# A change to a kernel

A Trainium2 kernel in raw Bass. Each change is traced through the code before it is run; then its result is given, and at the end why.

## The inputs

The reference program's inputs, by name, type and shape:

~~~text
x: float32 [3125, 128]
src: int32 [103125]
dst: int32 [103125]
edge_attr_32: float32 [103125, 32]
L0_gnn_W_msg: float32 [128, 128]
L0_gnn_b_msg: float32 [128]
L0_gnn_W_att: float32 [256, 1]
L0_gnn_b_att: float32 [1]
L0_gnn_W_ih: float32 [384, 128]
L0_gnn_b_ih: float32 [384]
L0_gnn_W_hh: float32 [384, 128]
L0_gnn_b_hh: float32 [384]
L0_gnn_gamma: float32 [128]
L0_gnn_beta: float32 [128]
L2_gnn_W_self: float32 [128, 128]
L2_gnn_b_self: float32 [128]
L2_gnn_W1: float32 [128, 128]
L2_gnn_gamma1: float32 [128]
L2_gnn_beta1: float32 [128]
L2_gnn_rm1: float32 [128]
L2_gnn_rv1: float32 [128]
L2_gnn_W2: float32 [128, 128]
L2_gnn_gamma2: float32 [128]
L2_gnn_beta2: float32 [128]
L2_gnn_rm2: float32 [128]
L2_gnn_rv2: float32 [128]
L3_gnn_W_l: float32 [128, 128]
L3_gnn_W_r: float32 [128, 128]
L3_gnn_W_e: float32 [32, 128]
L3_gnn_att: float32 [8, 16]
L3_gnn_bias: float32 [128]
L3_gnn_ln1_g: float32 [128]
L3_gnn_ln1_b: float32 [128]
L3_gnn_ln2_g: float32 [128]
L3_gnn_ln2_b: float32 [128]
L3_gnn_W1: float32 [128, 256]
L3_gnn_b1: float32 [256]
L3_gnn_W2: float32 [256, 128]
L3_gnn_b2: float32 [128]
~~~

## The kernel

This version passes the check below. Parts that the changes do not touch are left out, as marked.

~~~python
from contextlib import ExitStack
import concourse.bass as bass
from concourse import mybir
F32 = mybir.dt.float32
F16 = mybir.dt.float16
BF16 = mybir.dt.bfloat16
I32 = mybir.dt.int32
I16 = mybir.dt.int16
ALU = mybir.AluOpType
ACT = mybir.ActivationFunctionType
AX = mybir.AxisListType
ENGINE = mybir.EngineType
P = 128
D = 128
# ... lines 15 to 21 stand in the diff
DENOM_EPS = 1e-16
NONE = -3.0e38
BANKS = 8
# ... lines 25 to 34 left out
        self.last = n_nodes - (self.nb - 1) * P
# ... lines 36 to 50 left out
        self.groups = -(-(self.pairs + self.nb - 1) // 2)
# ... lines 52 to 56 left out
        self.sem, self.base, self.n = sem, base, 0
    def up(self, step=1):
        self.n += step
        return self.sem, step
    def at(self, value):
        return self.base + value
# ... lines 63 to 65 left out
        self.psum = ctx.enter_context(nc.psum_tensor("psum", [P, 8, 512], F32))
        self.bank = [self.psum[:, i, :] for i in range(8)]
# ... lines 68 to 70 left out
    def sb(self, scope, name, shape, dt=F32, side="left"):
        self.names += 1
        return scope.enter_context(self.nc.sbuf_tensor(f"{name}_{self.names}", shape, dt, side=side))
    def dram(self, name, shape, dt=F32):
        return self.nc.dram_tensor(name, shape, dt, kind="Internal").ap()
    def flag(self, name, gathers=False):
        if self.free[gathers]:
            sem, base = self.free[gathers].pop()
        else:
            self.names += 1
            sem, base = self.ctx.enter_context(self.nc.semaphore(f"{name}_{self.names}")), 0
        self.held.append((gathers, Signal(sem, base)))
        return self.held[-1][1]
# ... lines 84 to 98 left out
    def __init__(self, k, engine, row, n, top, at_once=8):
        self.k, self.engine, self.row, self.n, self.top, self.at_once = k, engine, row, n, top, at_once
# ... lines 101 to 106 left out
    def at(self, i):
        if i % self.at_once == 0:
            self.fill(i + self.at_once)
        return self.ready.pop(i)
# ... lines 111 to 115 left out
        self.k, self.last, self.every, self.src_table, self.dst_table = k, last, every, src_table, dst_table
# ... lines 117 to 168 left out
class CountTables:
    KEEP = 16
# ... lines 171 to 174 left out
        def sb(name, shape, dt=F32):
            return k.sb(scope, name, shape, dt, "right")
# ... lines 177 to 185 left out
        self.last = s.tiles - (self.kb - 1) * P
        self.cuts = [(lo, min(n, lo + 397)) for lo in range(0, n, 397)]
        kb, tiles = self.kb, s.tiles
        def sb(name, shape, dt=F32):
            return k.sb(scope, name, shape, dt)
# ... lines 191 to 198 left out
        self.before = sb("before", [P, kb, n], F16)
# ... lines 200 to 214 left out
    def sync(self, e):
        io, kb, last, tiles = self.k.io, self.kb, self.last, self.k.s.tiles
        full = (kb - 1) * P
# ... lines 218 to 235 left out
        for lo in range(0, n, tiles):
# ... lines 237 to 262 left out
        for j, (what, op) in enumerate(((P - 1, ALU.bitwise_and), (7, ALU.logical_shift_right))):
# ... lines 264 to 275 left out
        for to, of in ((self.lows, self.iota), (self.keys, self.far)):
            e.tensor_copy(to[:, :, :], of[:, :].rearrange("p (n o) -> p n o", o=1)
                               .to_broadcast([P, of.shape[1], 2])).then_inc(*v.up())
        for c, (lo, hi) in enumerate(self.cuts):
# ... lines 280 to 308 left out
        for to, more in ((self.clear, 1), (self.pair, PAIRS - 1)):
# ... lines 310 to 326 left out
        s, kb, bank = self.k.s, self.kb, self.k.bank
        e.wait_ge(self.before_ready.sem, self.before_ready.at(2))
        e.wait_ge(self.v.sem, self.v.at(1))
        for c, (lo, hi) in enumerate(self.cuts):
# ... lines 331 to 346 left out
        for c, (lo, hi) in enumerate(self.cuts):
# ... lines 348 to 352 left out
    k.ident = k.sb(k.ctx, "ident", [P, P])
# ... lines 354 to 356 left out
        def sb(name, shape, dt=F32):
            return k.sb(scope, name, shape, dt)
        src_pairs, dst_pairs = (io[x].rearrange("(g k) e -> g (k e)", k=2) for x in ("src_rows", "dst_rows"))
        groups = Path(k, scope, "e", io["dst_last"], 2, src_pairs, dst_pairs, 7, s.nb, 2 * s.padded)
# ... lines 361 to 366 left out
        k.e_rows = k.dram("e_rows", (3, steps))
# ... lines 368 to 372 left out
        e_first = sb("first", [P, en])
# ... lines 374 to 505 left out
    def __init__(self, k, scope, x, scale=1.0, room=None):
        self.k, self.x, self.scale = k, x, scale
# ... lines 508 to 546 left out
        self.k, self.x, self.mv, self.scale = k, x, mv, 1.0
# ... lines 548 to 554 left out
    s, full = k.s, (k.s.nb - 1) * P
# ... lines 556 to 559 left out
    keep, ring, cols = c.KEEP, 3, s.nb * s.w
# ... lines 561 to 564 left out
        def sb(name, shape, dt=F32):
            return k.sb(scope, name, shape, dt)
# ... lines 567 to 676 left out
        for to, what in ((self.msg[:, 0:D], io["L0_gnn_W_msg"]), (self.msg[:, D:D + 1], io["L0_gnn_W_att"][0:D, :]),
                         (self.dst[:, :], io["L0_gnn_W_att"][D:2 * D, :]),
                         (self.b_msg[:, :], io["L0_gnn_b_msg"].partition_broadcast(P)),
                         (self.b_att[:, :], io["L0_gnn_b_att"].partition_broadcast(P))):
# ... lines 681 to 684 left out
    ring, parts = 3, 4
# ... lines 686 to 688 left out
        def sb(name, shape, dt=F32):
            return k.sb(scope, name, shape, dt)
# ... lines 691 to 697 left out
        sigmoid, weighted, summed, summed_out = (k.flag(x) for x in ("sigmoid", "weighted", "summed", "summed_out"))
# ... lines 699 to 794 left out
        for to, what in ((self.ih[:, :], io["L0_gnn_W_ih_t"]), (self.hh[:, :], io["L0_gnn_W_hh_t"]),
                         (cols[:, 0:3], io["L0_gnn_b_ih_t"]), (cols[:, 3:6], io["L0_gnn_b_hh_t"]),
                         (cols[:, 6:7], self.k.column("L0_gnn_gamma")), (cols[:, 7:8], self.k.column("L0_gnn_beta"))):
# ... lines 798 to 806 left out
    new = nodes[:, :, :].rearrange("p b f -> p (b f)")
# ... lines 808 to 810 left out
        def sb(name, shape, dt=F32):
            return k.sb(scope, name, shape, dt)
# ... lines 813 to 913 left out
        self.scale, self.shift, self.rows = (k.sb(scope, x, [P, D]) for x in ("mix_scale", "mix_shift", "mix_rows"))
# ... lines 915 to 918 left out
    new = nodes[:, :, :].rearrange("p b f -> p (b f)")
    old = ht[:, :].rearrange("p (b f) -> p b f", f=D)
    groups = BlockGroups(s).all
    with ExitStack() as scope:
        def sb(name, shape, dt=F32):
            return k.sb(scope, name, shape, dt)
# ... lines 925 to 1049 left out
def hop(k, e, counts, halves, hopped, freed, first, start=0):
# ... lines 1051 to 1097 left out
def layer1(k, x, rdeg, counts, first, second, norm, mlp):
# ... lines 1099 to 1101 left out
    groups = BlockGroups(s).all
    by_row = k.io["edge_t"].rearrange("i r e -> r i e")
    with ExitStack() as scope:
        def sb(name, shape, dt=F32):
            return k.sb(scope, name, shape, dt)
# ... lines 1107 to 1121 left out
        with k.nc.Block() as block:
# ... lines 1123 to 1147 left out
            def _(e):
# ... lines 1149 to 1163 left out
                for n in range(3):
# ... lines 1165 to 1167 left out
                    for b in range(s.nb):
# ... lines 1169 to 1177 left out
                        e.activation(tmp[0:r, q % 4, 0, :], k.bank[q % 8][0:r, D:2 * D], ACT.Copy,
                                              scale=rdeg[0:r, b:b + 1]).then_inc(*lower.up())
# ... lines 1180 to 1247 left out
        def sb(name, shape):
            return k.sb(self.passing, name, shape, F32, "right")
# ... lines 1250 to 1264 left out
        for to, what in ((self.att[:, :], io["att_row"].partition_broadcast(P)),
                         (self.raw[:, 0, :], io["L3_gnn_W_l"]), (self.raw[:, 1, :], io["L3_gnn_W_r"]),
                         (self.cols[:, 0:1], k.column("L3_gnn_ln1_g")), (self.cols[:, 1:2], k.column("L3_gnn_ln1_b")),
                         (self.cols[:, 2:3], k.column("att_row"))):
# ... lines 1269 to 1272 left out
        for g, (lo, hi) in enumerate(groups):
# ... lines 1274 to 1286 left out
        last = v.n
# ... lines 1288 to 1290 left out
        for g, (lo, hi) in enumerate(groups):
# ... lines 1292 to 1305 left out
def layer2(k, x, rdeg, counts, halves, norm, mlp, ahead):
    s = k.s
    groups = BlockGroups(s).all
# ... lines 1309 to 1311 left out
    with ExitStack() as scope:
        def sb(name, shape, dt=F32):
            return k.sb(scope, name, shape, dt)
# ... lines 1315 to 1324 left out
        back, added, moments = k.flag("turned_back"), k.flag("added"), k.flag("moments")
# ... lines 1326 to 1328 left out
        with k.nc.Block() as block:
# ... lines 1330 to 1397 left out
            def _(e):
                for t in range(s.nb + 4):
                    if t < s.nb:
# ... lines 1401 to 1405 left out
                        e.activation(tmp[0:r, t % 3, 0, :], k.bank[t % NEXT][0:r, D:2 * D], ACT.Copy,
                                              scale=rdeg[0:r, t:t + 1]).then_inc(*lower.up())
                    for g, (lo, hi) in enumerate(groups):
                        n = cols_of(g)
                        if t == hi + 1:
# ... lines 1411 to 1413 left out
                            e.activation(mid[:, 0:n], first_bank[:, 0:n], ACT.Relu, bias=fac[:, 0, 1:2],
                                                 scale=fac[:, 0, 0:1]).then_inc(*relu.up())
# ... lines 1416 to 1418 left out
                            e.activation(out[:, 0:n], own_bank[:, 0:n], ACT.Identity, bias=fac[:, 1, 1:2],
                                                scale=1.0 / F16_SCALE).then_inc(*own.up())
# ... lines 1421 to 1474 left out
class EdgeTables:
    def __init__(self, k, scope, rows, over):
        s, steps = k.s, 2 * k.s.padded
        self.k, self.steps = k, steps
        self.first = over - -(-2 * steps // (4 * ROW))
        self.by_pair = rows[0:1, self.first:over, :].rearrange("o g f -> o (g f)")[:, 0:2 * steps].rearrange(
            "o (a n v) -> o a n v", a=2, v=2)
        def sb(name, shape, dt=F32):
            return k.sb(scope, name, shape, dt)
# ... lines 1484 to 1490 stand in the diff
        self.here = 16 * (9 + len(self.plan) - self.even)
    def sync(self, e):
        k, steps = self.k, self.steps
        io = k.io
        for to, what in ((self.src[:, :], k.e_src), (self.place[:, :], io["c_step"]), (self.rel[:, :], k.e_rel),
                         (self.regs[:, :, :], k.e_regs[:, 0:steps].rearrange("(o a) n -> o a n", o=1)),
                         (self.iota[:, :], io["c_iota"].partition_broadcast(P)),
                         (self.by_pair[:, :, :, :], k.e_rows[0:2, 0:steps].rearrange("(o a) (n v) -> o a n v", o=1, v=2)),
                         *((self.firsts[:, b.i:b.i + 1], k.e_rows[2, 2 * b.first:2 * b.first + 1].partition_broadcast(HEADS))
                           for b in self.plan[self.even:]),
# ... lines 1501 to 1507 stand in the diff
    part = 5
    first = max(hi for lo, hi in BlockGroups(s).all if hi + 7 < s.nb + 3)
    late = s.nb - first
    assert 0 < late <= 5 and first >= 18
    k.xl = k.dram("x_l", (s.n, ROW))
    h, raw, att, cols, inner = ahead.h, ahead.raw, ahead.att, ahead.cols, ahead.inner
    with ExitStack() as scope:
        def sb(name, shape, dt=F32):
            return k.sb(scope, name, shape, dt)
# ... lines 1517 to 1524 left out
        both = raw[:, 0:2, :].rearrange("p j f -> p (j f)")
        with k.nc.Block() as block:
            @block.sync
            def _(e):
                tables.sync(e)
                for lo in range(0, s.nb, part):
                    hi = min(lo + part, s.nb)
                    full = min(hi, s.nb - 1)
                    e.wait_ge(kept.sem, kept.at(hi))
                    e.dma_start(k.xl[lo * P:full * P, :].rearrange("(b l) f -> l b f", l=P),
                                                 xl[:, lo:full, :]).then_inc(*tables.stored.up(16))
                    if hi == s.nb:
                        e.dma_start(k.xl[full * P:s.n, :], xl[0:s.last, full, :]).then_inc(*tables.stored.up(16))
# ... lines 1538 to 1543 left out
            def _(e):
# ... lines 1545 to 1547 left out
                for b in range(s.nb + 3):
# ... lines 1549 to 1552 left out
                    if 5 <= b < 5 + late:
                        q = first + b - 5
                        e.activation(h[:, q, :], x[:, q, :], ACT.Relu, bias=ahead.outer[:, 1, q:q + 1],
                                                        scale=ahead.outer[:, 0, q:q + 1]).then_inc(*ahead.rows_done.up())
# ... lines 1557 to 1559 left out
                    if b < s.nb:
                        if b == first:
                            e.wait_ge(ahead.inner_factors.sem, ahead.inner_factors.at(1))
                        e.activation(rows[:, b, :], h[:, b, :], ACT.Identity, bias=inner[:, 1, b:b + 1],
                                                  scale=inner[:, 0, b:b + 1]).then_inc(*rows_done.up())
# ... lines 1565 to 1587 left out
            def _(e):
# ... lines 1589 to 1595 left out
                e.tensor_scalar(k.att_heads[:, LINES - HEADS:LINES], head_of[:, :], cols[:, 2:3], None, ALU.mult).then_inc(*v.up())
                for b in range(s.nb + 2):
# ... lines 1598 to 1605 left out
                    if b == 3:
                        e.wait_ge(ahead.outer_root.sem, ahead.outer_root.at(1))
                        ahead.factors_of(e, v, ahead.outer, norm.mv, first, s.nb).then_inc(*ahead.outer_factors.up())
# ... lines 1609 to 1617 left out
                    if b == 15:
                        e.wait_ge(ahead.inner_root.sem, ahead.inner_root.at(1))
                        ahead.factors_of(e, v, inner, ahead.mv, first, s.nb).then_inc(*ahead.inner_factors.up())
                    if b == 3:
                        e.tensor_copy(k.att[:, :], att[:, :]).then_inc(*v.up())
# ... lines 1623 to 1629 stand in the diff
        self.xr, self.parts = xr, k.sb(scope, "x_r_parts", [P, s.nb, 3, D], BF16)
        self.rest = rest.rearrange("p (b f) -> p b f", f=D)
    def split(self, e, c, done):
        at, rest = slice(5 * c, 5 * c + 5), self.rest
# ... lines 1634 to 1639 left out
        e.tensor_tensor(rest[:, :, :], self.xr[:, at, :], part[0], ALU.subtract).then_inc(*done.up())
        t = done.n
        e.wait_ge(done.sem, done.at(t))
        e.tensor_copy(part[1], rest[:, :, :]).then_inc(*done.up())
        t = done.n
        e.wait_ge(done.sem, done.at(t))
        e.tensor_tensor(part[2], rest[:, :, :], part[1], ALU.subtract).then_inc(*done.up())
# ... lines 1647 to 1651 left out
        self.first = RING - places
# ... lines 1653 to 1655 left out
        self.z = flat[:, (s.nb + 1) * ROW:size]
class Batch:
    def __init__(self, i, first, n):
# ... lines 1659 to 1668 stand in the diff
        first += n
    return found
def schedule(plan, groups, lag, late):
    slots, u = [], 0
    while u < groups:
        t, due = len(slots), []
        while u < groups and len(due) < (2 if t >= late else 1) and t >= lag:
            if next(b for b in plan if b.first <= u < b.over).over + 6 > t:
                break
            due.append(u)
            u += 1
        slots.append(due)
    return slots
# ... lines 1682 to 1688 stand in the diff
    assert s.nb % 5 == 0
# ... lines 1690 to 1696 stand in the diff
    def batch_at(t, piece):
        return next((b for b in plan if b.over + piece == t), None)
# ... lines 1699 to 1705 stand in the diff
        return 2 * (u + 1) + sum(b.first <= u for b in plan)
    def new_rows(b):
        return 16 * 2 * sum(a.two == b.two and a.i <= b.i for a in plan)
    with ExitStack() as scope:
        def sb(name, shape, dt=F32):
            return k.sb(scope, name, shape, dt)
        src, regs, place, iota, rel = tables.src, tables.regs, tables.place, tables.iota, tables.rel
        by_pair, firsts, rows2, loaded = tables.by_pair, tables.firsts, tables.rows2, tables.loaded
        edges = sb("edges", [DE, edge_slots, 4 * P])
# ... lines 1715 to 1723 stand in the diff
        ones = sb("ones", [1, scaled])
        both, near_hot = sb("both", [P, deep, 4, wide]), sb("node_hot", [P, deep, 4, P])
# ... lines 1726 to 1731 left out
        hots, products, joined, sloped, leaky, alphas = (k.flag(q) for q in (
            "hots", "logit_products", "joined", "sloped", "leaky", "alphas"))
        trials, lines_here, lines_kept, chained = (k.flag(q) for q in (
# ... lines 1735 to 1746 stand in the diff
        def lap(g):
            return 16 * (g // slots + 1)
        def edge_lap(g):
            return 2 * 16 * (g // edge_slots + 1)
        def bank_of(b):
            return k.bank[2 + b.two]
        def alphas_of(b):
            return bank_of(b)[0:b.lines, :]
        def by_head(j, b):
# ... lines 1756 to 1764 stand in the diff
                e.wait_ge(loaded.sem, loaded.at(here))
                pair = Registers(k, ENGINE.SP, regs[0:1, 0, :], 2 * groups, s.pairs)
# ... lines 1767 to 1769 left out
                def fetch(g):
                    r, r2, old = g % slots, g % slots // 2, g - slots
                    two = pair.at(2 * g), pair.at(2 * g + 1)
                    if g >= edge_slots:
                        e.wait_ge(products.sem, products.at(g - edge_slots + 1))
                    for j, at in enumerate(two):
                        e.dma_start(edges[:, g % edge_slots, j * 2 * P:(j + 1) * 2 * P].rearrange("d (t e) -> d t e", t=2),
                                    rows_of_pair(at)).then_inc(*edge_here[g % edge_slots].up(16))
# ... lines 1778 to 1782 left out
                for g in range(groups):
                    b = batch_at(g, -1)
                    if b:
                        if b.i >= 2:
                            e.wait_ge(less.sem, less.at(3 * (b.i - 1)))
                        for j in range(2):
                            e.dma_start(new[0:b.lines, b.two, j, :], by_head(j, b)).then_inc(*new_here[b.two].up(16))
# ... lines 1790 to 1792 left out
                e.dma_start(xr[:, 0:s.nb - 1, :], k.xl[0:full, :].rearrange("(b l) f -> l b f", l=P)).then_inc(*own_here.up(16))
                e.dma_start(xr[0:s.last, s.nb - 1, :], k.xl[full:s.n, :]).then_inc(*own_here.up(16))
                e.wait_ge(own_here.sem, own_here.at(32))
            @block.gpsimd
            def _(e):
                e.wait_ge(loaded.sem, loaded.at(here))
                e.wait_ge(tables.stored.sem, tables.stored.at(tables.stored.n))
                for g in range(groups):
# ... lines 1801 to 1805 left out
                    if g >= slots:
                        e.wait_ge(joined.sem, joined.at(g - slots + 1))
                    if g >= ring:
                        e.wait_ge(weighted.sem, weighted.at(g - ring + 1))
                    for j in range(4):
                        at = 4 * g + j
                        e.indirect_dma_start(
                            rows[:, g % ring, j * ROW:(j + 1) * ROW], None, k.xl,
                            bass.IndirectOffsetOnAxis(ap=src[:, at:at + 1], axis=0)).then_inc(*got[r].up(16))
# ... lines 1815 to 1828 stand in the diff
                            e.matmul(z[:, half], row_parts.parts[:, bass.ds(blocks[j], 1), q, :].rearrange("p o f -> p (o f)"),
                                     hot[:, two, half], start=j + q == 0, stop=False)
# ... lines 1831 to 1841 stand in the diff
                    c = g - b.first
# ... lines 1843 to 1876 stand in the diff
                        i = begun[u].i
                        e.wait_ge(spread.sem, spread.at(3 * i + 3))
# ... lines 1879 to 1884 left out
                    e.wait_ge(filled.sem, filled.at(u + 1))
                    e.wait_ge(weighted.sem, weighted.at(u + 1))
# ... lines 1887 to 1907 left out
            def _(e):
                def keep_ends(b):
                    if b.i:
                        e.wait_ge(chained.sem, chained.at(4 * b.i))
                    for j in range(2):
                        to, mark = line[:, j, :, 1:b.n + 1], fresh[:, j, :, 1:b.n + 1]
                        if j:
                            to, mark = to[:, :, ::-1], mark[:, :, ::-1]
# ... lines 1916 to 1948 stand in the diff
                        e.activation(apart[:, u % 2, j, :], iota[:, :], ACT.Abs,
                                            bias=rel[:, 4 * u + j:4 * u + j + 1], scale=-1.0).then_inc(*far.up())
                    e.wait_ge(far.sem, far.at(far.n))
                    e.activation(near_hot[:, at, 0:mine, :], apart[:, u % 2, 0:mine, :], ACT.Relu,
                                               bias=1.0, scale=-1.0).then_inc(*hot_scalar.up())
                e.wait_ge(loaded.sem, loaded.at(here))
                e.wait_ge(ready.sem, ready.at(1))
                for t in range(len(due)):
# ... lines 1957 to 1965 stand in the diff
                        slope(t)
                    b = batch_at(t, 4)
# ... lines 1968 to 1970 left out
            def _(e):
                e.memset(acc[:, :, :], 0.0).then_inc(*v.up())
                e.memset(ones[:, :], 1.0).then_inc(*v.up())
                e.memset(line[:, :, :, 0], NONE).then_inc(*v.up())
                e.memset(fresh[:, :, :, 0], NONE).then_inc(*v.up())
# ... lines 1976 to 1978 left out
                e.tensor_copy(mask[:, 0:D].rearrange("p (h c) -> p h c", c=CH),
                                   heads.rearrange("p (h o) -> p h o", o=1).to_broadcast([HEADS, HEADS, CH])).then_inc(*v.up())
# ... lines 1981 to 1983 left out
                def one_hots(g):
                    e.wait_ge(rel_here[g % slots // 2].sem, rel_here[g % slots // 2].at(lap(g)))
                    if g >= 2:
                        e.wait_ge(products.sem, products.at(g - 1))
# ... lines 1988 to 1994 stand in the diff
                        to, at, what = to[:, ::-1], at[:, ::-1], what[:, ::-1]
                    return e.tensor_tensor_scan(to, at, what, initial, ALU.add, ALU.max)
                def scan_alone(b):
                    e.wait_ge(alphas.sem, alphas.at(b.over))
                    e.wait_ge(new_here[b.two].sem, new_here[b.two].at(new_rows(b)))
                    if b.i:
                        e.wait_ge(back.sem, back.at(8 * b.i))
                    for j in range(2):
                        scan(b, j, NONE).then_inc(*trials.up())
                def scan_ends(b):
                    e.wait_ge(lines_kept.sem, lines_kept.at(4 * b.i + 4))
                    e.tensor_tensor_scan(
                        chain[:, :, :, :].rearrange("p j h c -> p (j h c)"), fresh[:, :, :, :].rearrange(
                            "p j h c -> p (j h c)"), line[:, :, :, :].rearrange("p j h c -> p (j h c)"),
                        NONE, ALU.add, ALU.max).then_inc(*chained.up())
                    e.wait_ge(chained.sem, chained.at(4 * b.i + 1))
                    for j in range(2):
                        what = chain[:, j, :, 0:b.n]
                        if j:
                            what = what[:, :, ::-1]
                        e.tensor_copy(taken[:, j, 0:b.lines].rearrange("p (c h) -> p h c", h=HEADS), what).then_inc(*chained.up())
# ... lines 2016 to 2022 stand in the diff
                    for j in range(2):
                        scan(b, j, carry[0:b.lines, j:j + 1]).then_inc(*tops.up())
                def below_top(b):
                    top = trial[0:b.lines, 0, :]
                    e.wait_ge(tops.sem, tops.at(3 * b.i + 2))
                    e.tensor_tensor(top, top, trial[0:b.lines, 1, :], ALU.max).then_inc(*tops.up())
                    e.wait_ge(tops.sem, tops.at(3 * b.i + 3))
                    e.tensor_tensor(trial[0:b.lines, 1, :], alphas_of(b), top, ALU.subtract).then_inc(*less.up())
                    e.tensor_tensor(fall[:, b.two, 0:1], carry[0:HEADS, 0:1], trial[0:HEADS, 0, 0:1], ALU.subtract).then_inc(*v.up())
                    t = v.n
                    e.scalar_tensor_tensor(last[0:b.lines, :], new[0:b.lines, b.two, 1, :], 0.0, top,
                                                   ALU.is_lt, ALU.mult).then_inc(*less.up())
                    e.wait_ge(v.sem, v.at(t))
                    e.scalar_tensor_tensor(fall[:, b.two, 1:2], new[0:HEADS, b.two, 0, 0:1], 0.0,
                                                   fall[:, b.two, 0:1], ALU.is_equal, ALU.mult).then_inc(*less.up())
                def spread_fall(b):
# ... lines 2039 to 2041 left out
                    e.tensor_scalar(is_first[:, :], iota[0:HEADS, :], node, None, ALU.is_equal).then_inc(*spread.up())
                    e.tensor_scalar(others[:, :], iota[0:1, :], node[0:1, :], None, ALU.not_equal).then_inc(*spread.up())
                    e.wait_ge(exps.sem, exps.at(2 * b.i + 2))
                    e.tensor_scalar(factor[:, :], mask[:, :], fall[:, b.two, 2:3], None, ALU.mult).then_inc(*spread.up())
                def weigh(u):
                    at, b = u % deep, batch_of(u)
                    if u >= deep:
                        e.wait_ge(totals.sem, totals.at(u - deep + 1))
# ... lines 2050 to 2063 stand in the diff
                        to = blocks[0][:, 0:scaled]
                        if u:
                            e.wait_ge(added.sem, added.at(adds(u - 1)))
# ... lines 2067 to 2075 left out
                def own_logits(c):
# ... lines 2077 to 2088 left out
                    e.scalar_tensor_tensor(z_own, z_own, NEG_SLOPE, z_own, ALU.mult, ALU.max).then_inc(*v.up())
# ... lines 2090 to 2120 left out
def feed_forward(k, x, h, acc, xr, own):
# ... lines 2122 to 2125 left out
    full = (s.nb - 1) * P
    pieces = ((0, 3), (3, per))
    with ExitStack() as scope:
        def sb(name, shape, dt=F32):
            return k.sb(scope, name, shape, dt)
        w1, w2, cols = sb("w1", [P, 2 * D]), sb("w2f", [P, 2, D]), sb("cols4", [P, 4])
        den, mid = sb("den", [P, s.nb, HEADS]), sb("mid4", [P, 2, s.nb * P])
        fall, ut = sb("own_fall", [P, 2, s.nb, HEADS]), sb("ut2", [P, s.nb * P])
# ... lines 2134 to 2143 left out
        weights, top = acc[:, :, D:D + HEADS], acc[:, :, D + HEADS:]
# ... lines 2145 to 2155 left out
        with k.nc.Block() as block:
# ... lines 2157 to 2242 left out
            def _(e):
# ... lines 2244 to 2246 left out
                def norm_rows(p):
                    e.wait_ge(factors.sem, factors.at(p + 1))
                    for b in range(p * per, (p + 1) * per):
                        e.activation(rows[:, b, :], h[:, b, :], ACT.Identity, bias=nbias[:, b:b + 1],
                                                  scale=rstd[:, b:b + 1]).then_inc(*rows_done.up())
# ... lines 2252 to 2330 left out
        def sb(name, shape, dt=F32):
            return k.sb(scope, name, shape, dt)
# ... lines 2333 to 2409 left out
~~~

## The check

Each version is built for the chip and then run in the instruction-level simulator with its race detector on. The run must end, and the outputs must be finite and agree with the reference within bounds. A version can fail by a data race, a semaphore race, a deadlock, NaN or inf, wrong values, a read of memory that it has not written, or a refusal by the build. The simulator fills memory that was never written with NaN and refuses most reads of bytes that still belong to an earlier tile.

## Change 1, to the kernel above

~~~diff
--- before.py
+++ after.py
@@ -15,7 +15,8 @@
 HEADS = 8
 CH = D // HEADS
 ROW = D
-LINES = 16 * HEADS
+TOGETHER_ROWS = 8
+LINES = TOGETHER_ROWS * HEADS
 DE = 32
 NEG_SLOPE = 0.2
 EPS = 1e-5
@@ -1484,7 +1485,7 @@
         self.src, self.regs = sb("src", [P, 4 * s.padded], I32), sb("regs", [1, 2, steps], I32)
         self.place, self.iota, self.rel = sb("place", [P, 16]), sb("iota", [P, P]), sb("rel", [P, 4 * s.padded])
         self.plan = batches(s.groups)
-        self.even = sum(b.first == 16 * b.i for b in self.plan)
+        self.even = sum(b.first == TOGETHER_ROWS * b.i for b in self.plan)
         self.firsts = sb("firsts", [HEADS, len(self.plan)])
         self.rows2 = sb("rows2", [P, 2, D])
         self.loaded, self.stored = k.lasting("attention_loaded"), k.lasting("x_l_stored")
@@ -1501,7 +1502,7 @@
                          (self.rows2[:, 0, :], io["L3_gnn_bias"].partition_broadcast(P)),
                          (self.rows2[:, 1, :], io["L3_gnn_b2"].partition_broadcast(P))):
             e.dma_start(to, what).then_inc(*self.loaded.up(16))
-        e.dma_start(self.firsts[:, 0:self.even], k.e_rows[2, 0:32 * self.even].rearrange("(i v) -> i v", v=32)[:, 0]
+        e.dma_start(self.firsts[:, 0:self.even], k.e_rows[2, 0:2 * TOGETHER_ROWS * self.even].rearrange("(i v) -> i v", v=2 * TOGETHER_ROWS)[:, 0]
                     .partition_broadcast(HEADS), allow_slow_non_contiguous=True).then_inc(*self.loaded.up(16))
 def project(k, x, norm, ahead, xr, xl, mean, w_e, tables, row_parts):
     s = k.s
@@ -1623,7 +1624,7 @@
                     if b == 4:
                         e.tensor_copy(w_e[:, :], raw[0:DE, 2, :]).then_inc(*v.up())
         k.stage_over()
-RING = 28
+RING = 24
 class RowParts:
     def __init__(self, k, scope, xr, rest):
         s = k.s
@@ -1659,10 +1660,9 @@
         self.i, self.first, self.n = i, first, n
         self.over, self.two, self.lines = first + n, i % 2, n * HEADS
 def batches(groups):
-    full = (groups - 16) // 16
-    rest = groups - 16 * full - 12
-    assert 6 <= rest <= 16
-    sizes = [16] * full + [rest, 6, 6]
+    short = [4, 4, 4, 4]
+    full, rest = divmod(groups - sum(short), TOGETHER_ROWS)
+    sizes = [TOGETHER_ROWS] * full + [rest] * (rest > 0) + short
     found, first = [], 0
     for i, n in enumerate(sizes):
         found.append(Batch(i, first, n))
@@ -1682,7 +1682,7 @@
 def attention(k, x, h, xr, w_e, acc, rows, own, loops, tables, row_parts):
     s, io, groups = k.s, k.io, k.s.groups
     steps = 2 * s.padded
-    ring, slots, edge_slots, deep, lag = RING, 6, 3, 4, 22
+    ring, slots, edge_slots, deep, lag = RING, 6, 3, 4, TOGETHER_ROWS + 6
     wide = D + 2 * HEADS
     scaled = D + HEADS
     cuts = s.nb // 5
@@ -1690,7 +1690,7 @@
     here = tables.here
     full = (s.nb - 1) * P
     plan = batches(groups)
-    due = schedule(plan, groups, lag, groups - 32)
+    due = schedule(plan, groups, lag, groups - 16)
     due.append([])
     slot_of = {u: t for t, some in enumerate(due) for u in some}
     begun = {b.first: b for b in plan}
@@ -1699,7 +1699,7 @@
     def batch_of(g):
         return next(b for b in plan if b.first <= g < b.over)
     def scalar_hots(u):
-        return 4 if slot_of[u] < groups - 2 else 2
+        return 4 if slot_of[u] < groups - 16 else 2
     def vector_hots(u):
         return sum(4 - scalar_hots(i) for i in range(u + 1))
     def adds(u):
@@ -1715,9 +1715,8 @@
         rel_row, hot = sb("rel_row", [P, slots, 4 * P], I16), sb("hot", [P, 2, 4 * P], BF16)
         bent = sb("bent", [P, 3, 4 * P])
         new, trial, last = sb("new", [P, 2, 2, 4 * P], BF16), sb("trial", [P, 2, 4 * P]), sb("last", [P, 4 * P])
-        weight = sb("weight", [P, 2, 4, 16, 2 * HEADS])
         begins = sb("begins", [1, 2, s.padded], BF16)
-        line, chain, fresh = sb("line", [1, 2, HEADS, 17]), sb("chain", [1, 2, HEADS, 17]), sb("fresh", [1, 2, HEADS, 17])
+        line, chain, fresh = sb("line", [1, 2, HEADS, TOGETHER_ROWS + 1]), sb("chain", [1, 2, HEADS, TOGETHER_ROWS + 1]), sb("fresh", [1, 2, HEADS, TOGETHER_ROWS + 1])
         carry, taken = sb("carry", [P, 2]), sb("taken", [1, 2, P])
         fall, mask = sb("fall", [HEADS, 2, 3]), sb("mask", [HEADS, scaled])
         factor, is_first, others = sb("factor", [HEADS, scaled]), sb("is_first", [HEADS, P]), sb("others", [1, P])
@@ -1735,12 +1734,13 @@
             "trials", "lines_here", "lines_kept", "chained"))
         carries_here, carried, tops, less, exps = (k.flag(q) for q in (
             "carries_here", "carried", "tops", "alpha_less", "alpha_exp"))
-        back, weights = k.flag("turned_back"), k.flag("weights")
+        back = k.flag("turned_back")
         spread, factors, filled, weighted = (k.flag(q) for q in ("spread", "factors", "filled", "weighted"))
         far, hot_scalar, hot_vector = k.flag("apart"), k.flag("hot_by_scalar"), k.flag("hot_by_vector")
         totals, added = k.flag("totals"), k.flag("added")
         split = k.flag("x_r_split")
-        z_banks, misc = (k.bank[0], k.bank[1], k.bank[4]), k.bank[5]
+        z_banks, sum_banks = (k.bank[0], k.bank[1]), (k.bank[6], k.bank[7])
+        assert 8 * LINES == 512 and 2 * LINES == P
         def summed_in(t):
             ends = [b.over - 1 for b in plan]
             return [g for g in (t - 2, t - 1) if 0 <= g < groups and (g == t - 1) == (g in ends)]
@@ -1756,9 +1756,15 @@
             return k.e_new[j][b.first:b.over, :].rearrange("c (o e) -> c o e", o=1).to_broadcast([b.n, HEADS, 4 * P])
         def rows_at(g):
             return rows[:, g % ring, :]
-        def weight_of(u, lo, hi):
+        def weight_bank(b):
+            return k.bank[4 + b.two]
+        def turned_of(u):
             b = batch_of(u)
-            return weight[:, b.two, :, u - b.first, lo:hi]
+            return weight_bank(b).rearrange("p (q v c h) -> p q v c h", q=2, v=4, h=HEADS)[:, :, :, u - b.first, :]
+        def ends_of(b, j):
+            return bank_of(b)[LINES:LINES + 1, j * P:j * P + b.lines]
+        def carries_of(b):
+            return bank_of(b)[LINES:LINES + b.lines, 2 * P:2 * P + 2]
         with k.nc.Block() as block:
             @block.sync
             def _(e):
@@ -1815,14 +1821,14 @@
             @block.tensor
             def _(e):
                 def begin(g):
-                    two, z = g % 2, z_banks[g % 3]
+                    two, z = g % 2, z_banks[g % 2]
                     blocks = [block_of.at(2 * g + j) for j in range(2)]
                     due_parts = min(2 * g + 1, s.nb - 1) // 5
                     if due_parts > min(max(2 * g - 1, 0), s.nb - 1) // 5:
                         e.wait_ge(split.sem, split.at(4 * due_parts))
                     e.wait_ge(hots.sem, hots.at(g + 1))
-                    if g >= 3:
-                        e.wait_ge(leaky.sem, leaky.at(g - 2))
+                    if g >= 2:
+                        e.wait_ge(leaky.sem, leaky.at(g - 1))
                     for j in range(2):
                         half = slice(j * 2 * P, (j + 1) * 2 * P)
                         for q in range(3):
@@ -1831,11 +1837,11 @@
                     e.wait_ge(edge_here[g % edge_slots].sem, edge_here[g % edge_slots].at(edge_lap(g)))
                     e.matmul(z, w_e[:, :], edges[:, g % edge_slots, :], start=False, stop=False).then_inc(*products.up())
                 def join(g):
-                    z = z_banks[g % 3]
+                    z = z_banks[g % 2]
                     e.wait_ge(got[g % slots].sem, got[g % slots].at(4 * lap(g)))
                     for j in range(4):
                         final = e.matmul(z[:, j * P:(j + 1) * P], rows_at(g)[:, j * P:(j + 1) * P], k.ident[:, :],
-                                         start=False, stop=j == 3)
+                                         start=False, stop=j == 3, is_transpose=True)
                     final.then_inc(*joined.up())
                 def head_sums(g):
                     b = batch_of(g)
@@ -1843,34 +1849,38 @@
                     low = LINES - HEADS - c * HEADS
                     e.wait_ge(leaky.sem, leaky.at(g + 1))
                     if c == 0 and b.i >= 2:
-                        e.wait_ge(weights.sem, weights.at(2 * (b.i - 1)))
+                        e.wait_ge(less.sem, less.at(3 * (b.i - 2) + 1))
                     e.matmul(alphas_of(b), k.att_heads[:, low:low + b.lines], bent[:, g % 3, :],
                              start=c == 0, stop=c == b.n - 1).then_inc(*alphas.up())
                 def turn_ends(b):
                     if b.i:
-                        e.wait_ge(weights.sem, weights.at(2 * b.i))
+                        e.wait_ge(lines_kept.sem, lines_kept.at(4 * b.i))
                     for j, at in enumerate((4 * P - 1, 0)):
                         e.wait_ge(trials.sem, trials.at(2 * b.i + j + 1))
-                        e.transpose(misc[0:1, j * P:j * P + b.lines], trial[0:b.lines, j, at:at + 1],
-                                                  k.ident[0:b.lines, 0:b.lines]).then_inc(*lines_here.up())
+                        e.matmul(ends_of(b, j), trial[0:b.lines, j, at:at + 1], k.ident[0:b.lines, 0:b.lines],
+                                 start=True, stop=True).then_inc(*lines_here.up())
                 def turn_carries(b):
+                    if b.i:
+                        e.wait_ge(tops.sem, tops.at(3 * b.i))
                     e.wait_ge(chained.sem, chained.at(4 * b.i + 3))
                     for j in range(2):
-                        e.transpose(misc[0:b.lines, 2 * P + j:2 * P + j + 1], taken[:, j, 0:b.lines],
-                                                    k.ident[0:1, 0:1]).then_inc(*carries_here.up())
+                        e.matmul(carries_of(b)[:, j:j + 1], taken[:, j, 0:b.lines], k.ident[0:1, 0:1],
+                                 start=True, stop=True).then_inc(*carries_here.up())
                 def turn_weights(b):
-                    if b.i:
-                        e.wait_ge(weights.sem, weights.at(2 * b.i))
+                    if b.i >= 2:
+                        e.wait_ge(weighted.sem, weighted.at(plan[b.i - 2].over))
+                        e.wait_ge(filled.sem, filled.at(plan[b.i - 2].over))
                     e.wait_ge(exps.sem, exps.at(2 * b.i + 1))
                     e.wait_ge(less.sem, less.at(3 * b.i + 2))
+                    bank = weight_bank(b)
                     for j in range(4):
-                        e.transpose(bank_of(b)[:, j * P:j * P + b.lines], trial[0:b.lines, 1, j * P:(j + 1) * P],
-                                            k.ident[0:b.lines, 0:b.lines]).then_inc(*back.up())
-                    for j in range(4):
-                        e.transpose(misc[:, j * P:j * P + b.lines], last[0:b.lines, j * P:(j + 1) * P],
-                                            k.ident[0:b.lines, 0:b.lines]).then_inc(*back.up())
+                        e.transpose(bank[:, j * LINES:j * LINES + b.lines], trial[0:b.lines, 1, j * P:(j + 1) * P],
+                                    k.ident[0:b.lines, 0:b.lines]).then_inc(*back.up())
+                    for j in range(4, 8):
+                        e.transpose(bank[:, j * LINES:j * LINES + b.lines], last[0:b.lines, (j - 4) * P:(j - 3) * P],
+                                    k.ident[0:b.lines, 0:b.lines]).then_inc(*back.up())
                 def sum_rows(u):
-                    at, bank = u % deep, k.bank[6 + u % 2]
+                    at, bank = u % deep, sum_banks[u % 2]
                     if u >= 2:
                         e.wait_ge(added.sem, added.at(adds(u - 2)))
                     if u in begun:
@@ -1916,33 +1926,21 @@
                         e.activation(mark, begins[:, j:j + 1, b.first:b.over].to_broadcast([1, HEADS, b.n]),
                                                    ACT.Copy).then_inc(*lines_kept.up())
                         e.wait_ge(lines_here.sem, lines_here.at(2 * b.i + 2))
-                        e.activation(to, misc[0:1, j * P:j * P + b.lines]
-                                                   .rearrange("p (c h) -> p h c", h=HEADS), ACT.Copy).then_inc(*lines_kept.up())
+                        e.activation(to, ends_of(b, j).rearrange("p (c h) -> p h c", h=HEADS), ACT.Copy).then_inc(*lines_kept.up())
                 def slope(g):
                     e.wait_ge(joined.sem, joined.at(g + 1))
                     if g >= 3:
                         e.wait_ge(alphas.sem, alphas.at(g - 2))
-                    e.activation(bent[:, g % 3, :], z_banks[g % 3], ACT.Copy, scale=NEG_SLOPE).then_inc(*sloped.up())
+                    e.activation(bent[:, g % 3, :], z_banks[g % 2], ACT.Copy, scale=NEG_SLOPE).then_inc(*sloped.up())
                 def exponentials(b):
                     e.wait_ge(less.sem, less.at(3 * b.i + 1))
                     e.activation(trial[0:b.lines, 1, :], trial[0:b.lines, 1, :], ACT.Exp).then_inc(*exps.up())
                     e.wait_ge(less.sem, less.at(3 * b.i + 3))
                     e.activation(fall[:, b.two, 2:3], fall[:, b.two, 1:2], ACT.Exp).then_inc(*exps.up())
-                def keep_weights(b):
-                    if b.i >= 2:
-                        e.wait_ge(weighted.sem, weighted.at(plan[b.i - 2].over))
-                        e.wait_ge(filled.sem, filled.at(plan[b.i - 2].over))
-                    for j, bank in enumerate((bank_of(b), misc)):
-                        e.wait_ge(back.sem, back.at(8 * b.i + 4 * j + 4))
-                        e.activation(
-                            weight[:, b.two, :, 0:b.n, j * HEADS:(j + 1) * HEADS],
-                            bank[:, :].rearrange("p (k c h) -> p k c h", k=4, h=HEADS)[:, :, 0:b.n, :], ACT.Copy).then_inc(*weights.up())
                 def fill(u):
                     at, mine = u % deep, scalar_hots(u)
                     if u >= deep:
                         e.wait_ge(totals.sem, totals.at(u - deep + 1))
-                    e.wait_ge(weights.sem, weights.at(2 * batch_of(u).i + 2))
-                    e.activation(both[:, at, :, D:], weight_of(u, 0, 2 * HEADS), ACT.Copy).then_inc(*filled.up())
                     if u >= 2:
                         e.wait_ge(hot_scalar.sem, hot_scalar.at(u - 1))
                     for j in range(mine):
@@ -1957,9 +1955,6 @@
                     b = batch_at(t, 1)
                     if b:
                         keep_ends(b)
-                    b = batch_at(t, 5)
-                    if b:
-                        keep_weights(b)
                     for u in (due[t + 1] if t + 1 < len(due) else []):
                         fill(u)
                     if t < groups:
@@ -1988,7 +1983,7 @@
                     e.tensor_scalar(hot[:, g % 2, :], rel_row[:, g % slots, :], place[:, 0:1], None, ALU.is_equal).then_inc(*hots.up())
                 def bend(g):
                     e.wait_ge(sloped.sem, sloped.at(g + 1))
-                    e.tensor_tensor(bent[:, g % 3, :], z_banks[g % 3], bent[:, g % 3, :], ALU.max).then_inc(*leaky.up())
+                    e.tensor_tensor(bent[:, g % 3, :], z_banks[g % 2], bent[:, g % 3, :], ALU.max).then_inc(*leaky.up())
                 def scan(b, j, initial):
                     to, at, what = trial[0:b.lines, j, :], new[0:b.lines, b.two, j, :], alphas_of(b)
                     if j:
@@ -2016,7 +2011,7 @@
                     e.tensor_copy(line[:, 0, :, 0], chain[:, 0, :, b.n]).then_inc(*chained.up())
                 def scan_all(b):
                     e.wait_ge(carries_here.sem, carries_here.at(2 * b.i + 2))
-                    e.tensor_copy(carry[0:b.lines, :], misc[0:b.lines, 2 * P:2 * P + 2]).then_inc(*v.up())
+                    e.tensor_copy(carry[0:b.lines, :], carries_of(b)).then_inc(*v.up())
                     t = v.n
                     e.wait_ge(v.sem, v.at(t))
                     e.wait_ge(lines_here.sem, lines_here.at(2 * b.i + 2))
@@ -2050,14 +2045,17 @@
                     for j in range(scalar_hots(u), 4):
                         e.tensor_scalar(near_hot[:, at, j, :], iota[:, :], rel[:, 4 * u + j:4 * u + j + 1],
                                                       None, ALU.is_equal).then_inc(*hot_vector.up())
-                    e.wait_ge(weights.sem, weights.at(2 * b.i + 1))
+                    e.wait_ge(back.sem, back.at(8 * b.i + 4))
                     e.tensor_tensor(
                         both[:, at, :, 0:D].rearrange("p v (h c) -> p v h c", c=CH),
                         rows_at(u).rearrange("p (v h c) -> p v h c", v=4, h=HEADS),
-                        weight_of(u, 0, HEADS).rearrange("p v (h o) -> p v h o", o=1).to_broadcast([P, 4, HEADS, CH]),
+                        turned_of(u)[:, 0, :, :].rearrange("p v (h o) -> p v h o", o=1).to_broadcast([P, 4, HEADS, CH]),
                         ALU.mult).then_inc(*weighted.up())
+                    e.wait_ge(back.sem, back.at(8 * b.i + 8))
+                    e.tensor_copy(both[:, at, :, D:].rearrange("p v (q h) -> p q v h", h=HEADS),
+                                  turned_of(u)).then_inc(*filled.up())
                 def add(u):
-                    bank = k.bank[6 + u % 2]
+                    bank = sum_banks[u % 2]
                     blocks = [acc[:, bass.ds(block_of.at(2 * u + j), 1), :].rearrange("p o f -> p (o f)") for j in range(2)]
                     e.wait_ge(totals.sem, totals.at(u + 1))
                     if u in begun:
~~~

### Trace

**Step 1. The hunks in order.**
- `LINES` goes from 128 to 64 through `TOGETHER_ROWS = 8`; `even` and the `firsts` load follow it.
- `RING` goes from 28 to 24.
- `batches` now gives full batches of 8, a remainder, then four batches of 4. `lag` becomes 14, the late point `groups - 16`, and the `scalar_hots` cut `groups - 16`.
- The SBUF tile `weight` and the flag `weights` go; `line`, `chain` and `fresh` shrink to 9 columns.
- PSUM: z uses banks 0 and 1, alphas stay in 2 and 3, turned weights take 4 and 5, and sums take 6 and 7. `misc` is gone. Ends and carries move into the alphas bank from partition 64.
- `join` gains `is_transpose=True`; the ends and carries become matmuls.
- `keep_weights` is removed. `weigh` on the Vector engine reads PSUM directly and now raises `filled`.

**Step 2. Batch plan and `firsts`.** Full batches start at 0, 8, 16, and so on. A nonzero remainder batch starts at 8·full and matches the `even` test. The first short batch then starts at 8·full+rest and does not match; with rest 0 it matches once, and the next, 4 later, does not. The matches are therefore a prefix. The slice end is 16·even, and groups is at least 8·full+rest+16, so it stays below 2·groups. The count `16 * (9 + len(self.plan) - self.even)` keeps its form.

**Step 3. Schedule by hand.** Batch 0 has over 8, so its u=0 may go at t=14, which equals `lag`. Batch k needs t ≥ 8k+14, which is where one group per slot arrives. The gather for g waits for `weighted` at g-23. At u=0 the gathers may be 24 ahead while 14 or so are needed, so the smaller ring is enough for this lag. How `RING - places` is used is left out.

For the last four batches, over is groups-12, -8, -4 and 0. Their earliest slots are groups-6, -2, +2 and +6. Two groups go per slot, so they occupy -6/-5, -2/-1, +2/+3 and +6/+7. Slots groups+4 and groups+5 are empty.

**Step 4. Two z banks.** `begin(g)` waits `leaky.at(g - 1)`, the completion of `bend(g-2)`, which last read bank g%2. Overwriting is closed. `bend(g-2)` needs `join(g-2)` on the same Tensor queue, so `begin` may run only one group ahead. The Tensor main loop is left out, so whether it runs further ahead is not shown.

**Step 5. `is_transpose=True` with `start=False`.** Can it accumulate? The Trainium skill's PSUM page says that transposes of 1- or 2-byte elements never accumulate. `k.ident` comes from `sb`, whose default is F32, and nothing printed makes `rows` narrower. For 4-byte elements the page reports that the bits are set, and confines the "never adds" rule to narrow ones. No fault follows from the text.

**Step 6. Ends and carries.** For 64 lines, `ends_of` writes partition 64 and `carries_of` partitions 64 to 127; `alphas_of` covers 0 to 63. Start partition 64 is a legal column tile. `start=True` clears only quadrants 2 and 3, so alphas keep their bits and data. The two carry matmuls clear bits but not each other's data. The values reach -3e38, which is finite, and meet 1 or 0.

Timing: `turn_ends` for j=0 waits `trials.at(2i+1)`, while the second scan still reads `alphas_of(b)` in the same bank. The Tensor engine writes quadrant 2 and the Vector engine reads quadrants 0 and 1. By quadrant this is allowed on the chip. A check by whole bank would object, but the chip's rule does not.

**Step 7. Turned weights: layout.** The bank is viewed as q=2, v=4, c=8, h=8, which is 512 columns. Transposes 0 to 3 fill q=0 and 4 to 7 fill q=1, with stride 64. A short batch writes 32 columns per block and reads c below 4, so nothing unwritten is read. `tensor_tensor` has one PSUM input. The `tensor_copy` shapes are both [P,2,4,8].

**Step 8. Turned weights: order.** Reuse of bank 4+two waits for `weighted` and `filled` of batch i-2, so overwriting is closed.

Does anything keep the Vector read out while the same bank is being written? `turn_weights` issues eight transposes into one `weight_bank(b)`, over all 128 partitions. `weigh` waits `back.at(8 * b.i + 4)` and then reads `turned_of(u)[:, 0, ...]` from that bank. Transposes 4 to 7 may still be writing it. The second wait, `8 * b.i + 8`, comes only after the multiply has been issued.

In the passing code the two halves went to `bank_of(b)` and `misc`, two banks, and each was read after its own four. The columns here differ, but the PSUM page says that a Tensor write and a Vector read on one bank and quadrant collide whatever the address. The guard must be by bank and quadrant, not by address.

**Step 9. Does another wait order it?** In the middle of the run, `bend(t)` follows `join(t)`, and Tensor matmuls complete in order. A `bend` issued between could therefore cover the transposes.

For the last batch, over = groups and its first `weigh` belongs to slot groups+6. The last join is that of group groups-1. The last earlier `sum_rows` belong to slot groups+3, since groups+4 and +5 are empty. The turned weights need `exps` of this batch, which the Scalar loop's `batch_at(t, 4)` appears to place at groups+4; that call's body is left out.

The waits on `totals` in `weigh` (u-3) and `add` concern those earlier sums. `spread_fall` waits for `exps`, not for `back`. `scan_alone` waits for the full `back` count only of the batch before its own, and no batch follows. No printed wait covers transposes 4 to 7, so the pair is unordered.

**Step 10. Remaining places.** `head_sums` waits `less.at(3 * (b.i - 2) + 1)`, after the subtraction that last read those alphas. `filled` now has one raiser, the Vector engine, so its count is in order; `sum_rows` waits `u+1` for it.

Batches of 4 bring `scan_alone(b+1)` close to `exponentials(b)`. It waits `back.at(8 * b.i)`, so a late Tensor slot for `turn_weights` could make a cycle. That slot is left out, so a deadlock is possible but not shown.

**Step 11. Weighing.** The strongest finding is the Vector multiply after four of the eight transposes into one bank. The Tensor engine may still be writing all quadrants of that bank, and for the last batch no printed wait closes the gap. The second is the ends matmul beside the second scan, which matters only under a whole-bank check. The deadlock over short batches and the one-ahead need of z rest on unseen loops. The forecast is that the race detector reports a PSUM bank conflict; the bytes themselves are disjoint, so a detector that looks only at bytes would let it through.

Verdict before the run: it fails with a data race (chance of passing: 36 in 100).

### Result

The version failed with a data race.

~~~text
PsumBankConflict: PSUM bank conflict (core 0): DVE READ(psum) and the earlier PE WRITE(psum) both use PSUM bank 4, partitions 0-31, and nothing orders them: the earlier instruction is PE instruction #5127 and engine DVE is only synchronized with PE instructions through #5123.
Prior Instruction I-32060 :  PE Matmult out=[dt.float32@psum_set+2496:[[4096, 128], [1, 64]]] in=[dt.float32@ident_7_set:[[128, 64], [1, 64]], dt.float32@last_169_set+384:[[512, 64], [1, 128]]] start_tensor_calc=True stop_tensor_calc=True is_transpose=True tile_size=(64, 128) tile_position=(0, 0)  update:S[turned_back_194]++1
Current Instruction I-48710 : DVE TensorTensor wait:S[turned_back_194]>=4 out=[dt.float32@both_182_set:[[2304, 128], [144, 4], [1, 128]]] in=[dt.float32@rows_149_set:[[12288, 128], [1, 512]], dt.float32@psum_set+2048:[[4096, 128], [64, 4], [1, 8], [0, 16]]] op=AluOpType.mult  update:S[weighted_198]++1
~~~

## Trying a fix

Steps 8 and 9 found it. Offset 2496 is 448 past bank 4's 2048: transpose j=7, PE #5127. `turned_back` >= 4 covers only j=0 to 3, through #5123. `weigh` must await all eight; the final `+ 8` wait then repeats it.

~~~diff
--- before.py
+++ after.py
@@ -2046,5 +2046,5 @@
                         e.tensor_scalar(near_hot[:, at, j, :], iota[:, :], rel[:, 4 * u + j:4 * u + j + 1],
                                                       None, ALU.is_equal).then_inc(*hot_vector.up())
-                    e.wait_ge(back.sem, back.at(8 * b.i + 4))
+                    e.wait_ge(back.sem, back.at(8 * b.i + 8))
                     e.tensor_tensor(
                         both[:, at, :, 0:D].rearrange("p v (h c) -> p v h c", c=CH),
@@ -2052,5 +2052,4 @@
                         turned_of(u)[:, 0, :, :].rearrange("p v (h o) -> p v h o", o=1).to_broadcast([P, 4, HEADS, CH]),
                         ALU.mult).then_inc(*weighted.up())
-                    e.wait_ge(back.sem, back.at(8 * b.i + 8))
                     e.tensor_copy(both[:, at, :, D:].rearrange("p v (q h) -> p q v h", h=HEADS),
                                   turned_of(u)).then_inc(*filled.up())
~~~

The multiply and the copy now both follow the eighth transpose, so no write to the weight bank is left open beside them. `turn_weights` issues all eight without a wait between, so the higher count adds no cycle; no increment or tile changes. The run stopped at the first batch: a deadlock over the short batches, or wrong sums from `join`, could still show. That risk is moderate, and a pass is likelier than not. Chance of passing: 77 in 100.

The patched version deadlocked.

~~~text
DeadlockException: Deadlock detected!
simulate(): machine quiescent with 26 timeline(s) still parked — deadlock:
  core 0 I-28069: parked on SemWait { wait: SyncWait { sync_type: semaphore, id: 141, ant_name: Some("alpha_less_192"), wait_mode: sem_ge_imm, wait_value: Some(75), wait_reg: None }, receive_overhead_ns: 0 }
  core 0 I-31115: parked on SemWait { wait: SyncWait { sync_type: semaphore, id: 122, ant_name: Some("c_emptied_82"), wait_mode: sem_ge_imm, wait_value: Some(596), wait_reg: None }, receive_overhead_ns: 8 }
  core 0 I-45077: parked on DeviceAcquire { device: Engine { engine: PE, component: WAIT_STAGE }, role: OTHER, parts: DeviceParts { mask: 65535, mode: 0 } }
  core 0 I-45077: parked on SemWait { wait: SyncWait { sync_type: semaphore, id: 106, ant_name: Some("rows_ready_44"), wait_mode: sem_ge_imm, wait_value: Some(79), wait_reg: None }, receive_overhead_ns: 29 }
[cut]
~~~

### A second try, on top of the first

The conflict no longer shows; a deadlock does. The message is cut. `alpha_less` >= 75 fits `3 * (b.i - 1)` with b.i = 26, so batch 24's `less` increments are incomplete; `3 * b.i + 3` would also give batch 24. Bases of the other two semaphores are not printed. Likely cause: step 10's cycle. `scan_alone(b+1)` awaits `back.at(8 * (b.i + 1))` from `turn_weights(b)`, which awaits `exps`, likely raised in Scalar slot over+4 behind `slope`. `short = [4, 4, 4, 4]` puts the next batch's end in that very slot; Vector then holds back the `less` increments of batch b that Scalar needs first. The passing plan kept ends at least six apart. A repair must space them; batches of eight and seven do, leaving pipeline order alone.

~~~diff
--- before.py
+++ after.py
@@ -1661,7 +1661,8 @@
         self.over, self.two, self.lines = first + n, i % 2, n * HEADS
 def batches(groups):
-    short = [4, 4, 4, 4]
-    full, rest = divmod(groups - sum(short), TOGETHER_ROWS)
-    sizes = [TOGETHER_ROWS] * full + [rest] * (rest > 0) + short
+    count = -(-groups // TOGETHER_ROWS) + 1
+    short = count * TOGETHER_ROWS - groups
+    assert 0 < short <= count
+    sizes = [TOGETHER_ROWS] * (count - short) + [TOGETHER_ROWS - 1] * short
     found, first = [], 0
     for i, n in enumerate(sizes):
~~~

Ends now lie seven or eight slots apart, so `turn_weights` can precede the next scan. `short` is 8 to 15, so the `even` matches remain a prefix and the `firsts` slice stays inside. Sevens keep the lag at 14, within the ring of 24. The left-out loops may hide another cycle, and the fp32 transposes that must add in `join` could still give wrong values. Chance of passing: 66 in 100.

The patched version passed the check.

The run of the first try no longer reports the bank conflict, and that of the second passes; the patched version was not run on a chip. The wait cures the reported fault. The new plan ends the deadlock, but its cycle was guessed from left-out loops, and no run separates `rest` from the four short batches. It gives up the change's batches of 4; batches of at most 8 and the smaller ring stay. That a repair "must space them" was too strict: placing the awaited work earlier in its queue could also break such a cycle. The feared "wrong values" from `join` did not show.

## Why change 1 failed

The Trainium skill's PSUM page decides the case: a Tensor write and a Vector read on one bank and quadrant collide, at disjoint columns too. In the starting kernel the halves went to `bank_of(b)` and `misc`, and `keep_weights` read each bank after its own four transposes.

Behind that fault stood a deadlock. The rule there: an engine must not wait in its queue for a result that needs work placed later in that same queue. `scan_alone` waits on the Vector engine for the previous batch's turned weights, so, with the work of each batch left in its slots, the ends of two batches have to lie far enough apart for those to be made first. The starting plan asserted `6 <= rest` and ended in sixes. That this wait closed the cycle is likely; the loops that would show it are left out.

On a chip, by the same page, overlapping accesses give status 1004 and wrong data for colliding reads.

The trace in hindsight. Step 8 decided the first fault, with the right lines and the rule by bank and quadrant.

Step 9 followed only the last batch to the end, while the reported pair fits the first `weigh` of batch 0. Its remark that a `bend` "could therefore cover the transposes" was left open; in this pair nothing covered them. It leaned on left-out loops for the slot of `exponentials`, and steps 4 and 10 leaned on them for the Tensor loop.

Step 10 named a possible deadlock over batches of 4, which the first fault hid. The deadlock after the first try fits it, and step 11 ranked it too low. Steps 2 and 3 followed the starts and slots of the new plan without asking how far apart its ends must lie.

The doubt in step 6 about ends beside the second scan did not matter: the patched version keeps that quadrant layout and passes. It also keeps the transposes of step 5.

To carry over. When two results that had separate PSUM banks are packed into one, check that each read by another engine is ordered, before or after, against every write into that bank and quadrant, not only against the writes of the columns it reads. When batches shrink, check also that each wait on the batch before can still be met in time.
